# A change to a kernel

A Trainium2 kernel in raw Bass. Each change is traced through the code before it is run; then its result is given, and at the end why.

## The inputs

From the reference program:

~~~python
kernel_name = 'mk_prb_d1_jaxref_r4_0c5936'
_drawn_inputs = setup_inputs
def setup_inputs(seed: int=0):
    np.random.seed(seed)
    _w = jnp.asarray
    def _L0_attn_setup():
        import jax, jax.numpy as jnp
        import numpy as np
        HIDDEN = 512
        KEY = 512
        EPS = 1e-05
        key = jax.random.key(seed)
        k1, k2, k3 = jax.random.split(key, 3)
        B, S = (4, 512)
        x = jax.random.normal(k1, (B, S, HIDDEN), dtype=jnp.float32)
        bq = 1.0 / np.sqrt(HIDDEN)
        qkv = jax.random.uniform(k2, (HIDDEN, KEY * 3), minval=-bq, maxval=bq, dtype=jnp.float32)
        bo = 1.0 / np.sqrt(KEY)
        o_proj = jax.random.uniform(k3, (KEY, HIDDEN), minval=-bo, maxval=bo, dtype=jnp.float32)
        gamma = jnp.ones((HIDDEN,), dtype=jnp.float32)
        beta = jnp.zeros((HIDDEN,), dtype=jnp.float32)
        return {'x': x, 'qkv': qkv, 'o_proj': o_proj, 'gamma': gamma, 'beta': beta}
    _L0_attn_in = _L0_attn_setup()
    def _L0_ffn_setup():
        import jax, jax.numpy as jnp
        import numpy as np
        def _sparsify_2to4(h):
            B, S, I = h.shape
            g = h.reshape(B, S, I // 4, 4)
            a = jnp.abs(g)
            _, idx = jax.lax.top_k(a, 2)
            pos = jnp.arange(4)
            mask = (pos == idx[..., 0:1]) | (pos == idx[..., 1:2])
            return (g * mask.astype(g.dtype)).reshape(B, S, I)
        key = jax.random.key(seed)
        k1, k2, k3, k4 = jax.random.split(key, 4)
        B, S, H, I = (4, 512, 512, 2048)
        x = jax.random.normal(k1, (B, S, H), dtype=jnp.float32)
        w_gate = jax.random.normal(k2, (H, I), dtype=jnp.float32) / np.sqrt(H)
        w_up = jax.random.normal(k3, (H, I), dtype=jnp.float32) / np.sqrt(H)
        w_down = jax.random.normal(k4, (I, H), dtype=jnp.float32) / np.sqrt(I)
        return {'x': x, 'w_gate': w_gate, 'w_up': w_up, 'w_down': w_down}
    _L0_ffn_in = _L0_ffn_setup()
    _d = {'L0_attn_x': _L0_attn_in['x'], 'L0_attn_qkv': _L0_attn_in['qkv'], 'L0_attn_o_proj': _L0_attn_in['o_proj'], 'L0_attn_gamma': _L0_attn_in['gamma'], 'L0_attn_beta': _L0_attn_in['beta'], 'L0_ffn_w_gate': _L0_ffn_in['w_gate'], 'L0_ffn_w_up': _L0_ffn_in['w_up'], 'L0_ffn_w_down': _L0_ffn_in['w_down']}
    _x0 = _d['L0_attn_x']
    _d['L0_attn_x'] = jax.random.normal(jax.random.fold_in(jax.random.key(seed), 1), (1, 2048, 512), dtype=_x0.dtype)
    del _x0
    return _d
def setup_inputs(seed=0):
    import zlib
    import numpy as np
    out = dict(_drawn_inputs(seed))
    spreads = {'L0_attn_gamma': (1.0, 0.6), 'L0_attn_beta': (0.0, 0.526)}
    factors = {'L0_attn_qkv': 3.124, 'L0_attn_o_proj': 2.993}
    for name, (base, spread) in spreads.items():
        noise = np.random.default_rng([zlib.crc32(name.encode()), seed]).standard_normal(out[name].shape)
        drawn = base * np.exp(spread * noise) if base else spread * noise
        out[name] = jnp.asarray(drawn.astype(out[name].dtype))
    for name, factor in factors.items():
        out[name] = (out[name] * factor).astype(out[name].dtype)
    return out
~~~

## The kernel

This version passes the check below. Parts that the changes do not touch are left out, as marked.

~~~python
import concourse.bass as bass
from concourse import mybir
from contextlib import ExitStack
ALU = mybir.AluOpType
ACT = mybir.ActivationFunctionType
AX = mybir.AxisListType
F32 = mybir.dt.float32
F32R = mybir.dt.float32r
BF16 = mybir.dt.bfloat16
P = 128
W = 512
EPS = 1e-5
MASKED = -3.0e38
A11, A12, A22, S3, S1, S2, S4 = range(7)
B11, B21, B22, T1, T2, T3, T4 = range(7)
NOP = 7
def attention_ffn(nc, x, x_t, qkv_t, o_proj, gamma, beta, w_units, w_down, out):
    _, S, D = x.shape
    KT = D // P
    NT = S // P
    NCH = S // W
    TC = W // P
    G = 4
    NJ = w_down.shape[0] // (G * P)
    SCALE = float(D) ** -0.5
# ... lines 26 to 33 left out
    row_stats_dram = nc.dram_tensor("row_stats", (NCH, 4, TC, P), F32, kind="Internal").ap()
    xn_dram = nc.dram_tensor("xn_t", (NCH, KT, P, W), F32, kind="Internal").ap()
    resid_dram = nc.dram_tensor("resid", (NT, P, D), F32, kind="Internal").ap()
    NQ = 2 * NJ
    N_Q = 2 * NQ
    ND = N_Q
    wop_dram = nc.dram_tensor("w_operands", (NQ, P, 4 * 2 * NOP * P), F32, kind="Internal").ap()
    def fills(kind, n):
        return [(kind, n, k) for k in range(KT)]
# ... lines 43 to 57 left out
    before = {3: [z[1][0]]}
# ... lines 59 to 93 left out
    def key_tiles(i):
        return [range(g, min(g + TC, i + 1)) for g in range(0, i + 1, TC)]
    HEAD = 2
    turn_no, prod_no, split_no, group_no = {}, {}, {}, {}
    def groups_of(kind, i):
        ng = len(key_tiles(i))
        return range(0, min(HEAD, ng)) if kind == "head" else range(HEAD, ng)
# ... lines 101 to 103 left out
        elif kind in ("head", "attend"):
# ... lines 105 to 110 left out
        elif kind in ("qk_weight", "vo_weight", "z", "v"):
            prod_no[kind, n, k] = len(prod_no)
            split_no[kind, n, k] = len(split_no)
    PROD_RING, TURN_RING, PT_RING = 4, 3, 2
    with ExitStack() as ctx:
        def sem(name):
            return ctx.enter_context(nc.semaphore(name))
        KB = 1024
        base = (nc.sbuf_base + 31) // 32 * 32
        def at(name, offset, shape, dt):
            return nc.alloc_sbuf_tensor_at(name, shape, dt, offset=base + offset)
        bank = [ctx.enter_context(nc.psum_tensor(f"bank{b}", [P, W], F32)) for b in range(8)]
# ... lines 123 to 137 left out
        first_raw = at("first_raw", 144 * KB, [P, 2, G * W], F32)
        xw = [at(f"xw{i}", o * KB, [P, TC, D], F32) for i, o in enumerate((80, 120))]
        rows_wide = at("rows_wide", 88 * KB, [P, 4, TC, P], F32)
        spread = [at("spread0", 48 * KB, [P, 2, W], F32)] + [at(f"spread{c}", o * KB, [P, 4, W], F32) for c, o in ((1, 24), (2, 56), (3, 88))]
        X_hi = [at(f"X_hi{o}", 8 * o * KB, [P, 2, W], F32R) for o in range(NOP)]
        X_lo = [at(f"X_lo{o}", (8 * o + 4) * KB, [P, 2, W], F32R) for o in range(NOP)]
        X_raw = [at(f"X_raw{o}", (8 * o + 4) * KB, [P, 2, W], F32) for o in range(NOP)]
        beats_a, beats_b = at("beats_a", 160 * KB, [P, 2, W], BF16), at("beats_b", 162 * KB, [P, 2, W], BF16)
        beats_c, pair_sum = at("beats_c", 164 * KB, [P, 2, W], BF16), at("pair_sum", 166 * KB, [P, 2, W], BF16)
        wset = [at("wset0", 128 * KB, [P, 4, 2, NOP, P], F32R), at("wset1", 64 * KB, [P, 4, 2, NOP, P], F32R)]
        wsum = [at("wsum0", 128 * KB, [P, 4, 2, NOP, P], F32), at("wsum1", 64 * KB, [P, 4, 2, NOP, P], F32)]
        wsum_early = at("wsum_early", 160 * KB, [P, 4, NOP, P], F32)
        acc = at("acc", 96 * KB, [P, 2 * TC, D], F32)
        dw = at("dw", 112 * KB, [P, 2, 2, 2, D], F32R)
# ... lines 152 to 164 left out
        def small(name, cols, dt=F32):
            o = small_end[0]
            n = 1
            for c in cols:
                n *= c
            small_end[0] += (4 * n + 31) // 32 * 32
            return at(name, o, [P, *cols], dt)
# ... lines 172 to 199 left out
        prod_full, prod_hi, prod_free = sem("prod_full"), sem("prod_hi"), sem("prod_free")
        vec_step = sem("vec_step")
        max_ready, exp_ready, group_attended, rows_ready = sem("max_ready"), sem("exp_ready"), sem("group_attended"), sem("rows_ready")
        w_raw_loaded = [[sem(f"w_raw{i}_loaded{m}") for m in range(4)] for i in range(2)]
        w_step, w_summed, w_hi, w_op_ready = sem("w_step"), sem("w_summed"), sem("w_hi"), sem("w_op_ready")
        set_stored, set_loaded = [sem("set0_stored"), sem("set1_stored")], [sem("set0_loaded"), sem("set1_loaded")]
        X_loaded = [sem(f"X_loaded{o}") for o in (0, 1, 2)] + [sem("X_loaded_b12")]
        X_summed, X_hi_ready, X_ready = sem("X_summed"), sem("X_hi_ready"), sem("X_ready")
        dw_loaded, dw_hi, dw_ready = [sem("dw_loaded0"), sem("dw_loaded1")], sem("dw_hi"), sem("dw_ready")
        acc_loaded, out_stored = sem("acc_loaded"), sem("out_stored")
        full = [sem("gate_full"), sem("up_full")]
        kept = [sem("gate_kept"), sem("up_kept")]
        summed = [sem("gate_summed"), sem("up_summed")]
# ... lines 213 to 215 left out
        PICK = 11
        X_ORDER = (B11, B21, T2, T3, T1, B22, T4)
        F_P1, F_P2, F_P6, F_P7, F_P5, F_P3, F_P4, FILLS = 1, 2, 3, 4, 5, 6, 7, 7
        block = ctx.enter_context(nc.Block())
        def w_raw(m, k):
            return (raw if m < 2 else first_raw)[:, m % 2, k * W:(k + 1) * W]
        def sums_at(q, m):
            return wsum_early[:, m, :, :] if q == 1 else wsum[q % 2][:, m, 1, :, :]
        def sum_at(q, o):
            return wsum_early[:, :, o, :] if q == 1 else wsum[q % 2][:, :, 1, o, :]
        def row_over(c, row):
            src = row_bank[row][:].rearrange("p (o w) -> p o w", o=1) if c == 0 and row >= 2 else spread[c][:, row:row + 1, :]
            return src.broadcast_to((P, 2, W))
        def a_tile(n, r):
            return hid_a[(2 * n + r) % 6]
        def b_tile(n, r):
            return hid_b[(2 * n + r) % 8]
        def unit_of(d, r):
            n = 2 * (d // 2) + r // 2
            return a_tile(n, r % 2) if d % 2 == 0 else b_tile(n, r % 2)
        down_half = [*range(ND - 2), ND - 1, ND - 2]
        def dw_at(j):
            return dw if j < ND // 2 - 1 else dw_last
        def dw_raw_at(j):
            return dw_raw if j < ND // 2 - 1 else dw_last_raw
        def mag_at(i):
            return mag if i < ND - 2 else last_mag[i - (ND - 2)]
        def hs_hi_at(i):
            return hs_hi if i < ND - 2 else last_hi[i - (ND - 2)]
        def hs_lo_at(i):
            return hs_lo if i < ND - 2 else last_lo[i - (ND - 2)]
        def down_bank(i, t):
            return bank[((6, 7, 2, 3), (0, 1, 4, 5), (6, 7, 2, 3))[i - (ND - 3)][t] if i >= ND - 3 else 6 + (TC * i + t) % 2]
        def a_free(n):
            return G * (2 * ((n - 3) // 2) + 1) if n >= 3 else 0
        def b_free(n):
            return G * (2 * ((n - 4) // 2) + 2) if n >= 4 else 0
        @block.sync
        def _(sp):
# ... lines 255 to 263 left out
            def load_xt(c):
                for h in range(2):
                    sp.dma_start(xt_raw[c][h][:], xt_chunks[c][:, 2 * h:2 * h + 2, :]).then_inc(xt_loaded[c], 16)
# ... lines 267 to 270 left out
            def load_set(q):
                for m in range(4):
                    sp.dma_start(sums_at(q, m)[:, 0:4, :], w_units[4 * q + m]).then_inc(w_raw_loaded[q % 2][m], 16)
            def flat(q):
                return wset[q % 2][:].bitcast(F32).rearrange("p m h o i -> p (m h o i)")
            def store_set(q):
                sp.wait_ge(w_op_ready, 4 * q + 4)
                sp.dma_start(wop_dram[q], flat(q)).then_inc(set_stored[q % 2], 16)
            def load_made(n):
                q = n % NQ
                sp.wait_ge(set_stored[q % 2], 16 * (q // 2 + 1))
                sp.dma_start(flat(n), wop_dram[q]).then_inc(set_loaded[n % 2], 16)
            def load_X(p, o, k0, c):
                sp.dma_start(X_raw[o][:], xn_dram[c, k0:k0 + 2].rearrange("k p w -> p k w")).then_inc(X_loaded[3 if o == T3 else o], 16)
            def load_down(j):
                for h in range(2):
                    sp.dma_start(dw_raw_at(j)[:, h, 1, :, :], down_units[j % NJ, h]).then_inc(dw_loaded[h], 16)
            for kind, n, k in steps:
                if kind == "xw_load":
                    sp.wait_ge(stats_ready, n - 1)
# ... lines 291 to 305 left out
                elif kind == "xn_store":
                    for h in range(2):
                        sp.wait_ge(xn_ready[n], h + 1)
                        sp.dma_start(xn_dram[n, 2 * h:2 * h + 2].rearrange("k p w -> p k w"), xt_raw[n][h][:]).then_inc(xn_stored[n], 16)
                elif kind == "w_load":
                    sp.wait_ge(prod_full, prod_no["z", NCH - 1, KT - 1] + 1)
                    sp.wait_ge(prod_full, prod_no["v", NCH - 1, KT - 1] + 1)
                    load_set(0)
            sp.wait_ge(prod_full, len(prod_no))
            for c in (0, 1):
                sp.wait_ge(xn_stored[c], 32)
            load_X(0, B11, 0, 0)
            load_X(0, T3, 0, 1)
            load_X(0, B22, 2, 1)
            load_X(0, B21, 2, 0)
            load_set(1)
            store_set(0)
            sp.wait_ge(rows_ready, NT)
            sp.dma_start(resid_dram[NT - 1], rows[:, (NT - 1) % 2, :]).then_inc(resid_stored, 16)
            sp.wait_ge(group_attended, len(group_no))
            sp.wait_ge(resid_stored, 16 * NT)
            load_down(0)
            sp.dma_start(acc[:], resid_dram[0:2 * TC].rearrange("t p d -> p t d")).then_inc(acc_loaded, 16)
            for n in range(N_Q + 2):
                d = n - 2
                if n == NQ - 1:
                    for c in (2, 3):
                        sp.wait_ge(xn_stored[c], 32)
                    sp.wait_ge(full[1], FILLS * n + F_P1)
                    load_X(1, B11, 0, 2)
                    sp.wait_ge(full[1], FILLS * n + F_P7)
                    load_X(1, T3, 0, 3)
                    sp.wait_ge(full[1], FILLS * n + F_P3)
                    load_X(1, B22, 2, 3)
                    load_X(1, B21, 2, 2)
                if n + 2 < N_Q:
                    sp.wait_ge(full[1], FILLS * (n + 1))
                    if n + 2 < NQ:
                        sp.wait_ge(set_stored[n % 2], 16 * (n // 2 + 1))
                        load_set(n + 2)
                    else:
                        load_made(n + 2)
                if n + 1 < NQ:
                    store_set(n + 1)
                if d >= 0 and d % 2 == 1 and d + 1 < ND:
                    if d + 1 == ND - 2:
                        sp.wait_ge(full[1], FILLS * (N_Q - 1))
                    else:
                        sp.wait_ge(down_full, TC * (d + 1))
                    load_down((d + 1) // 2)
                if d >= 0 and d % NQ >= NQ - 2:
                    for t in range(TC):
                        tile = (down_half[d] % 2) * TC + t
                        sp.wait_ge(added, TC * d + t + 1)
                        sp.dma_start(out_tiles[(d // NQ) * 2 * TC + tile], acc[:, tile, :]).then_inc(out_stored, 16)
                    if d == NQ - 1:
                        sp.wait_ge(out_stored, 16 * 2 * TC)
# ... lines 363 to 375 left out
            def small_step(ins):
                nonlocal done
                done += 1
                ins.then_inc(pool_step, 1)
                pool.wait_ge(pool_step, done)
# ... lines 381 to 393 left out
        def _(pe):
            def three(dst, pairs, **flags):
                for n, ((l_hi, l_lo), (r_hi, r_lo)) in enumerate(pairs):
                    pe.matmul(dst, l_hi, r_hi, start=(n == 0 and flags.get("first", True)), stop=False)
                    pe.matmul(dst, l_hi, r_lo, start=False, stop=False)
                    last = pe.matmul(dst, l_lo, r_hi, start=False, stop=(n == len(pairs) - 1 and flags.get("last", True)))
                return last
            def bank_of_product(no):
                if no >= PROD_RING:
                    pe.wait_ge(prod_free, no - PROD_RING + 1)
                return prod_bank[no % PROD_RING]
            def cols(t, k, a, b):
                return t[0][:, k, a:b], t[1][:, k, a:b]
            def product(kind, n, k, lhs, a, rhs, width=W):
                no = prod_no[kind, n, k]
                three(bank_of_product(no)[:, 0:width], [(cols(lhs, q, a, a + P), cols(rhs, q, 0, width)) for q in range(KT)]
                      ).then_inc(prod_full, 1)
            def row_bank_free(no):
                if no < TURN_RING - 1:
                    pe.wait_ge(xh_scaled, 2)
                elif no == TURN_RING - 1:
                    pe.wait_ge(rows_kept, 2)
            def turn_rows(n):
                no = turn_no["row_turn", n]
                if no >= TURN_RING:
                    pe.wait_ge(turn_free, no - TURN_RING + 1)
                row_bank_free(no)
                pe.wait_ge(scale_ready, n + 1)
                pe.transpose(turn_bank[no % TURN_RING][0:4 * TC, 0:P], row_stat[:, n, :, :, :].rearrange("p v t o -> p (v t o)"),
                             ident[:]).then_inc(turn_full, 1)
            def turn_probs(n, g):
                no = turn_no["probs", n, g]
                dst_bank = turn_bank[no % TURN_RING]
                if no >= TURN_RING:
                    pe.wait_ge(turn_free, no - TURN_RING + 1)
                row_bank_free(no)
                for b, t in enumerate(key_tiles(n)[g]):
                    last = pe.transpose(dst_bank[:, b * P:(b + 1) * P], raw[:, n % 2, t * P:(t + 1) * P], ident[:])
                last.then_inc(turn_full, 1)
            def attend_group(n, g):
                keys, slot = key_tiles(n)[g], group_no[n, g] % PT_RING
                pe.wait_ge(turn_free, turn_no["probs", n, g] + 1)
                three(o_bank[:], [((pT_hi[:, slot, b * P:(b + 1) * P], pT_lo[:, slot, b * P:(b + 1) * P]),
                                   (v_hi[g][:, b, :], v_lo[g][:, b, :])) for b, t in enumerate(keys)],
                      first=(g == 0), last=(g == len(key_tiles(n)) - 1)).then_inc(group_attended, 1)
# ... lines 439 to 502 left out
            pe.wait_ge(turn_free, len(turn_no))
            def block_product(m, n, w_op, x_op, dst, first):
                for kt in range(2):
                    u = wset[n % 2][:, 2 * m + kt, :, w_op, :]
                    x_hi, x_lo = X_hi[x_op][:, kt, :], X_lo[x_op][:, kt, :]
                    pe.matmul(dst[:], u[:, 0, :], x_hi, start=(first and kt == 0), stop=False, skip_group_check=True)
                    pe.matmul(dst[:], u[:, 0, :], x_lo, start=False, stop=False, skip_group_check=True)
                    last = pe.matmul(dst[:], u[:, 1, :], x_hi, start=False, stop=(kt == 1), skip_group_check=True)
                last.then_inc(full[m], 1)
            def gate_up(n):
                X, Y, Z = bank[0:2], bank[2:4], bank[4:6]
                new_X = n % NQ == 0
                def X_wait(i):
                    if new_X:
                        pe.wait_ge(X_ready, NOP * (n // NQ) + i + 1)
                X_wait(0)
                if n < NQ:
                    pe.wait_ge(w_op_ready, 4 * n + 2)
                else:
                    pe.wait_ge(set_loaded[n % 2], 16 * ((n - NQ) // 2 + 1))
                if n:
                    pe.wait_ge(silu_ready, 4 * (n - 1) + 3)
                block_product(0, n, A11, B11, X[0], True)
                if n:
                    pe.wait_ge(hid_ready, 4 * (n - 1) + 3)
# ... lines 528 to 596 left out
        def _(act):
            def exponentials(n):
                act.wait_ge(max_ready, n + 1)
                probs = raw[:, n % 2, 0:(n + 1) * P]
                nc.scalar.activation(probs, probs, ACT.Exp, bias=neg_max[:, n % 2:n % 2 + 1], scale=SCALE,
                                     accum_out=row_sum[:, n:n + 1]).then_inc(exp_ready, 1)
            def probs_hi(n, g):
                no, gno = turn_no["probs", n, g], group_no[n, g]
                act.wait_ge(turn_full, no + 1)
                if gno >= PT_RING:
                    act.wait_ge(group_attended, gno - PT_RING + 1)
                width = len(key_tiles(n)[g]) * P
                nc.scalar.copy(pT_hi[:, gno % PT_RING, 0:width], turn_bank[no % TURN_RING][:, 0:width]).then_inc(turn_hi, 1)
            def operands_hi(q, m):
                act.wait_ge(w_summed, q + 1)
                if q == 1:
                    act.wait_ge(group_attended, len(group_no))
                nc.scalar.copy(wset[q % 2][:, m, 0, :, :], sums_at(q, m)).then_inc(w_hi, 1)
            def down_hi(j):
                for h in range(2):
                    act.wait_ge(dw_loaded[h], 16 * (j + 1))
                    nc.scalar.copy(dw_at(j)[:, h, 0, :, :], dw_raw_at(j)[:, h, 1, :, :]).then_inc(dw_hi, 1)
            def X_halves(p, some):
                for i in some:
                    o = X_ORDER[i]
                    if o in (B11, B21, B22):
                        act.wait_ge(X_loaded[o], 16 * (p + 1))
                    else:
                        act.wait_ge(X_summed, 4 * p + {T1: 1, T2: 2, T4: 3, T3: 4}[o])
                    if p:
                        act.wait_ge(full[1], FILLS * (NQ - 1) + i + 1)
                    nc.scalar.copy(X_hi[o][:], X_raw[o][:]).then_inc(X_hi_ready, 1)
            affines = 0
            exp_done = set()
            for kind, n, k in steps:
                if kind == "split":
                    act.wait_ge(w_loaded[n][k], 16)
                    nc.scalar.copy(turned[n][0][:, k, :], w_raw(n, k)).then_inc(w_hi_ready[n], 1)
                elif kind == "xh":
                    if (n, k) == (0, 0):
# ... lines 637 to 644 left out
                    if n == 3 and k == 0:
                        act.wait_ge(xn_stored[2], 32)
                    nc.scalar.copy(xT_hi[n][:, k, :], h).then_inc(xh_hi_ready, 1)
                elif kind == "x_turn" and k == 1:
                    act.wait_ge(rows_turned, 4)
                    for row in range(2):
                        nc.scalar.copy(spread[0][:, row, :], row_bank[row][:]).then_inc(rows_kept, 1)
                elif kind in ("qk_weight", "vo_weight", "z", "v"):
                    no = prod_no[kind, n, k]
# ... lines 654 to 657 left out
                    if (kind, n, k) == ("v", NCH - 1, 0):
                        act.wait_ge(xn_ready[n], 2)
                    nc.scalar.copy(dst[:, k, :], prod_bank[no % PROD_RING][:]).then_inc(prod_hi, 1)
                elif kind == "w_hi":
                    operands_hi(n, k)
                elif kind == "rows_store":
                    act.wait_ge(rows_ready, n + 1)
                    act.dma_start(resid_dram[n], rows[:, n % 2, :]).then_inc(resid_stored, 16)
                elif kind == "rows_load" and n >= 2:
                    act.wait_ge(resid_stored, 16 * (n - 1))
                    act.dma_start(rows[:, n % 2, :], x_tiles[n]).then_inc(rows_loaded[n % 2], 16)
                elif kind == "head":
                    for g in groups_of(kind, n):
                        probs_hi(n, g)
                    if n == NT - 1:
                        X_halves(0, range(2))
                elif kind == "attend":
                    for g in groups_of(kind, n):
                        probs_hi(n, g)
                        if g == HEAD and n + 1 < NT and n + 1 not in exp_done:
                            exp_done.add(n + 1)
                            exponentials(n + 1)
                elif kind == "exp":
                    if n not in exp_done:
                        exp_done.add(n)
                        exponentials(n)
            X_halves(0, range(2, NOP))
            def snapshot(m, n, fill, src, dst, wait_hid, wait_hs):
                act.wait_ge(full[m], FILLS * n + fill)
                if wait_hid:
                    act.wait_ge(hid_ready, wait_hid)
                if wait_hs:
                    act.wait_ge(hs_ready, wait_hs)
                nc.scalar.copy(dst[:], src[:]).then_inc(kept[m], 1)
            def magnitude(i, r):
                nc.scalar.activation(mag_at(i)[:, r, :], unit_of(down_half[i], r)[:], ACT.Abs).then_inc(mag_ready, 1)
            def kept_hi(i):
                for r in range(G):
                    act.wait_ge(picked, G * i + r + 1)
                    nc.scalar.copy(hs_hi_at(i)[:, r, :], unit_of(down_half[i], r)[:]).then_inc(hs_hi_ready, 1)
            def last_silu(n):
                act.wait_ge(summed[0], 2 * n + 2)
                nc.scalar.activation(g_sum[1][:], g_sum[1][:], ACT.Silu).then_inc(silu_ready, 1)
            def seeds(n):
                snapshot(0, n, F_P1, bank[0], bank[2], 4 * (n - 1) + 1 if n else 0, 0)
                snapshot(1, n, F_P1, bank[1], bank[3], 0, 0)
            def magnitudes(i):
                act.wait_ge(down_full, TC * i)
                for r in range(G):
                    if r % 2 == 0:
                        act.wait_ge(hid_ready, 4 * (2 * (i // 2) + r // 2 + 1))
                    magnitude(i, r)
            for n in range(N_Q):
# ... lines 711 to 714 left out
                else:
                    if i >= 0:
                        magnitudes(i)
                    seeds(n)
                act.wait_ge(full[0], FILLS * n + F_P2)
                nc.scalar.activation(g_sum[0][:], bank[2][:], ACT.Silu).then_inc(silu_ready, 1)
                early = n == 0 or 3 <= n < NQ - 1
# ... lines 722 to 742 left out
                nc.scalar.activation(g_sum[2][:], g_sum[2][:], ACT.Silu).then_inc(silu_ready, 1)
                act.wait_ge(full[0], FILLS * n + F_P3)
                if n:
                    act.wait_ge(hid_ready, 4 * (n - 1) + 3)
                nc.scalar.activation(g_sum[3][:], bank[0][:], ACT.Silu).then_inc(silu_ready, 1)
                if n < N_Q - 1:
                    last_silu(n)
                if n == 2:
                    for m in range(4):
                        operands_hi(n + 1, m)
                if n == NQ - 1:
                    X_halves(1, range(NOP))
            act.wait_ge(hid_ready, 4 * (N_Q - 1))
            act.wait_ge(full[1], FILLS * (N_Q - 1))
            magnitude(ND - 2, 0)
            magnitude(ND - 2, 1)
            act.wait_ge(hid_ready, 4 * (N_Q - 1) + 2)
            magnitude(ND - 2, 3)
            act.wait_ge(hid_ready, 4 * (N_Q - 1) + 3)
            magnitude(ND - 2, 2)
            act.wait_ge(full[1], FILLS * N_Q)
            for r in range(G - 1):
                magnitude(ND - 1, r)
# ... lines 766 to 771 left out
        def _(dve):
            made = [0]
            def step(ins):
                made[0] += 1
                ins.then_inc(vec_step, 1)
                return made[0]
            def probs_lo(n, g):
                no = turn_no["probs", n, g]
                width, slot = len(key_tiles(n)[g]) * P, group_no[n, g] % PT_RING
                dve.wait_ge(turn_hi, group_no[n, g] + 1)
                nc.vector.tensor_tensor(pT_lo[:, slot, 0:width], turn_bank[no % TURN_RING][:, 0:width], pT_hi[:, slot, 0:width].bitcast(F32),
                                        ALU.subtract).then_inc(turn_free, 1)
            def sums(q):
                s1, s2, s3, s4, a11, a12, a22 = (sum_at(q, o) for o in (S1, S2, S3, S4, A11, A12, A22))
                for m in range(4):
                    dve.wait_ge(w_raw_loaded[q % 2][m], 16 * (q // 2 + 1))
                nc.vector.tensor_tensor(s1, s3, a22, ALU.add).then_inc(w_step, 1)
                dve.wait_ge(w_step, 3 * q + 1)
                nc.vector.tensor_tensor(s2, s1, a11, ALU.subtract).then_inc(w_step, 1)
                nc.vector.tensor_tensor(s3, a11, s3, ALU.subtract).then_inc(w_step, 1)
                dve.wait_ge(w_step, 3 * q + 3)
                nc.vector.tensor_tensor(s4, a12, s2, ALU.subtract).then_inc(w_summed, 1)
            def operands_lo(q, m):
                dve.wait_ge(w_hi, 4 * q + m + 1)
                nc.vector.tensor_tensor(wset[q % 2][:, m, 1, :, :], sums_at(q, m), wset[q % 2][:, m, 0, :, :].bitcast(F32),
                                        ALU.subtract).then_inc(w_op_ready, 1)
            def down_lo(j):
                for h in range(2):
                    dve.wait_ge(dw_hi, 2 * j + h + 1)
                    nc.vector.tensor_tensor(dw_at(j)[:, h, 1, :, :], dw_raw_at(j)[:, h, 1, :, :], dw_at(j)[:, h, 0, :, :].bitcast(F32),
                                            ALU.subtract).then_inc(dw_ready, 1)
            def X_sum(p, dst, a, b):
                nc.vector.tensor_tensor(X_raw[dst][:], X_raw[a][:], X_raw[b][:], ALU.subtract).then_inc(X_summed, 1)
            def X_lo_half(p, i):
                o = X_ORDER[i]
                dve.wait_ge(X_hi_ready, NOP * p + i + 1)
                nc.vector.tensor_tensor(X_lo[o][:], X_raw[o][:], X_hi[o][:].bitcast(F32), ALU.subtract).then_inc(X_ready, 1)
            def X_first(p):
                dve.wait_ge(X_loaded[B11], 16 * (p + 1))
                dve.wait_ge(X_loaded[3], 16 * (p + 1))
                if p:
                    dve.wait_ge(full[1], FILLS * (NQ - 1) + F_P5)
                X_sum(p, T1, T3, B11)
            def X_second(p):
                dve.wait_ge(X_loaded[B22], 16 * (p + 1))
                dve.wait_ge(X_summed, 4 * p + 1)
                X_sum(p, T2, B22, T1)
            def X_third(p):
                dve.wait_ge(X_loaded[B21], 16 * (p + 1))
                dve.wait_ge(X_summed, 4 * p + 2)
                if p:
                    dve.wait_ge(full[1], FILLS * (NQ - 1) + F_P4)
                X_sum(p, T4, B21, T2)
            def X_fourth(p):
                X_sum(p, T3, B22, T3)
            for kind, n, k in steps:
                if kind == "split":
                    dve.wait_ge(w_hi_ready[n], k + 1)
                    nc.vector.tensor_tensor(turned[n][1][:, k, :], w_raw(n, k), turned[n][0][:, k, :].bitcast(F32),
                                            ALU.subtract).then_inc(w_ready[n], 1)
                elif kind == "stat":
                    if k == 0:
# ... lines 834 to 888 left out
                elif kind == "xh":
                    dve.wait_ge(xh_hi_ready, KT * n + k + 1)
                    nc.vector.tensor_tensor(xT_lo[n][:, k, :], xh_raw[n][:, k, :], xT_hi[n][:, k, :].bitcast(F32),
                                            ALU.subtract).then_inc(xh_ready, 1)
                elif kind in ("qk_weight", "vo_weight", "z", "v"):
                    no = prod_no[kind, n, k]
# ... lines 895 to 899 left out
                    nc.vector.tensor_tensor(dst_lo[:, k, :], prod_bank[no % PROD_RING][:], dst_hi[:, k, :].bitcast(F32),
                                            ALU.subtract).then_inc(prod_free, 1)
                elif kind == "scores":
                    groups, slot, parts = key_tiles(n), n % 2, 0
# ... lines 904 to 916 left out
                    diagonal = raw[:, slot, n * P:(n + 1) * P]
                    nc.vector.tensor_tensor(diagonal, src[:, full_w:full_w + P], causal[:], ALU.add).then_inc(prod_free, 1)
                    dve.wait_ge(prod_free, prod_no[kind, n, len(groups) - 1] + 1)
                    done = step(nc.vector.reduce_max(part_max[:, slot, parts:parts + 1], diagonal, AX.X))
# ... lines 921 to 925 left out
                elif kind == "head":
                    for g in groups_of(kind, n):
                        probs_lo(n, g)
                    inverse_made = step(nc.vector.reciprocal(inv_sum[:, n:n + 1], row_sum[:, n:n + 1]))
                elif kind == "attend":
                    if n == NT - 1:
                        X_first(0)
                        X_second(0)
                    for g in groups_of(kind, n):
                        probs_lo(n, g)
                        if n == NT - 1 and g == HEAD:
                            X_third(0)
                            X_fourth(0)
                    if n == NT - 1:
                        dve.wait_ge(X_summed, 4)
                        for i in range(4):
                            X_lo_half(0, i)
                        sums(1)
                        for i in range(4, NOP):
                            X_lo_half(0, i)
                elif kind == "rows":
                    slot = n % 2
# ... lines 948 to 953 left out
                    nc.vector.scalar_tensor_tensor(out=rows[:, slot, :], in0=o_bank[:], scalar=inv_sum[:, n:n + 1],
                                                   in1=rows[:, slot, :], op0=ALU.mult, op1=ALU.add).then_inc(rows_ready, 1)
            def add_sum(m, n, src, fill, dst, snaps):
                dve.wait_ge(full[m], FILLS * n + fill)
                dve.wait_ge(kept[m], 3 * n + snaps)
                nc.vector.tensor_tensor(dst[:], src[:], dst[:], ALU.add).then_inc(summed[m], 1)
            def first_hidden(n):
                dve.wait_ge(silu_ready, 4 * n + 1)
                dve.wait_ge(full[1], FILLS * n + F_P2)
                if a_free(n):
                    dve.wait_ge(hs_ready, a_free(n))
                nc.vector.tensor_tensor(a_tile(n, 0)[:], g_sum[0][:], bank[3][:], ALU.mult).then_inc(hid_ready, 1)
            def hidden(n, result, sums, silu, up):
                dve.wait_ge(silu_ready, 4 * n + result)
                if sums:
                    dve.wait_ge(summed[1], 2 * n + sums)
                nc.vector.tensor_tensor(up[:], silu[:], up[:], ALU.mult).then_inc(hid_ready, 1)
            def add_down(i, t):
                no, d = TC * i + t, down_half[i]
                tile = (d % 2) * TC + t
                if i % NQ < 2 and t == 0:
                    dve.wait_ge(acc_loaded, 16 * (i // NQ + 1))
                if i == ND - 2:
                    dve.wait_ge(added, no - TC + 1)
                dve.wait_ge(down_full, no + 1)
                nc.vector.tensor_tensor(acc[:, tile, :], down_bank(i, t)[:], acc[:, tile, :], ALU.add).then_inc(added, 1)
            def first_beats(i):
                dve.wait_ge(mag_ready, G * (i + 1))
                m = mag_at(i)
                nc.vector.tensor_tensor(beats_a[:], m[:, 0:G:2, :], m[:, 1:G:2, :], ALU.is_ge).then_inc(pick_step, 1)
                nc.vector.tensor_tensor(beats_b[:], m[:, 0:2, :], m[:, 2:4, :], ALU.is_ge).then_inc(pick_step, 1)
            def last_beats(i):
                m = mag_at(i)
                nc.vector.tensor_tensor(beats_c[:, 0, :], m[:, 0, :], m[:, 3, :], ALU.is_ge).then_inc(pick_step, 1)
                nc.vector.tensor_tensor(beats_c[:, 1, :], m[:, 1, :], m[:, 2, :], ALU.is_ge).then_inc(pick_step, 1)
            def count_beats(i):
# ... lines 990 to 996 left out
                nc.vector.tensor_tensor(pair_sum[:, 0, :], pair_sum[:, 0, :], beats_a[:, 0, :], ALU.add).then_inc(pick_step, 1)
                nc.vector.tensor_tensor(pair_sum[:, 1, :], pair_sum[:, 1, :], beats_a[:, 0, :], ALU.subtract).then_inc(pick_step, 1)
                nc.vector.tensor_tensor(beats_b[:, 0, :], beats_a[:, 1, :], beats_b[:, 0, :], ALU.subtract).then_inc(pick_step, 1)
                nc.vector.tensor_tensor(beats_b[:, 1, :], beats_b[:, 1, :], beats_a[:, 1, :], ALU.add).then_inc(pick_step, 1)
                dve.wait_ge(pick_step, picks + PICK)
            def keep(i, r):
                wins, bound, rule = ((pair_sum[:, 0, :], 2.0, ALU.is_ge), (pair_sum[:, 1, :], 1.0, ALU.is_ge),
                                     (beats_b[:, 0, :], 0.0, ALU.is_ge), (beats_b[:, 1, :], 1.0, ALU.is_le))[r]
                h = unit_of(down_half[i], r)
                nc.vector.scalar_tensor_tensor(out=h[:], in0=wins, scalar=bound, in1=h[:], op0=rule, op1=ALU.mult).then_inc(picked, 1)
            def kept_lo(i, r):
                dve.wait_ge(hs_hi_ready, G * i + r + 1)
                nc.vector.tensor_tensor(hs_lo_at(i)[r][:], unit_of(down_half[i], r)[:], hs_hi_at(i)[:, r, :].bitcast(F32),
                                        ALU.subtract).then_inc(hs_ready, 1)
            def last_block(n):
                add_sum(0, n, bank[4], F_P4, g_sum[1], 3)
                add_sum(1, n, bank[5], F_P4, a_tile(n, 1), 3)
                hidden(n, 4, 2, g_sum[1], a_tile(n, 1))
            for n in range(N_Q):
# ... lines 1016 to 1022 left out
                    count_beats(i)
                    keep(i, 0)
                    keep(i, 1)
                if n == 0:
                    operands_lo(1, 0)
                    operands_lo(1, 1)
                elif n <= 2:
                    sums(n + 1)
                if n == 1:
                    for m in range(4):
                        operands_lo(2, m)
                if n >= 4 and n % 2 == 0:
                    down_lo(n // 2 - 1)
                elif n == N_Q - 1:
                    down_lo(ND // 2 - 1)
                add_sum(0, n, bank[4], F_P7, g_sum[2], 3)
                add_sum(1, n, bank[5], F_P7, b_tile(n, 1), 3)
                if n == 0:
                    operands_lo(1, 2)
                    operands_lo(1, 3)
                if picks:
                    keep(i, 2)
# ... lines 1045 to 1048 left out
                if picks:
                    kept_lo(i, 2)
                    kept_lo(i, 3)
                dve.wait_ge(full[1], FILLS * n + F_P3)
                dve.wait_ge(silu_ready, 4 * n + 3)
                if b_free(n):
# ... lines 1055 to 1057 left out
                nc.vector.tensor_tensor(b_tile(n, 0)[:], g_sum[3][:], bank[1][:], ALU.mult).then_inc(hid_ready, 1)
                if n < N_Q - 1:
                    last_block(n)
                if n == 1:
                    down_lo(0)
                if n == NQ - 1:
                    X_first(1)
                    add_down(i, 0)
                    X_second(1)
                    X_third(1)
                    add_down(i, 1)
                    X_fourth(1)
                    dve.wait_ge(X_summed, 8)
                    X_lo_half(1, 0)
                    add_down(i, 2)
                    X_lo_half(1, 1)
                    X_lo_half(1, 2)
                    add_down(i, 3)
                    for o in range(3, NOP):
                        X_lo_half(1, o)
                elif picks and n < NQ - 1:
                    operands_lo(n + 1, 0)
                    operands_lo(n + 1, 1)
                    add_down(i, 0)
                    operands_lo(n + 1, 2)
                    operands_lo(n + 1, 3)
                    add_down(i, 1)
                    add_down(i, 2)
                    if n + 2 < NQ:
                        sums(n + 2)
                    add_down(i, 3)
                elif picks and n < N_Q - 1:
# ... lines 1090 to 1118 left out
INPUTS = ["L0_attn_x", "x_t", "L0_attn_qkv", "L0_attn_o_proj", "L0_attn_gamma", "L0_attn_beta",
          "w_units", "L0_ffn_w_down"]
def kernel(**inputs):
# ... lines 1122 to 1126 left out
    def unit_blocks(w):
        blocks = w.reshape(2, 2, P, 4, P, 2, 2).transpose(3, 5, 1, 2, 6, 0, 4)
        return np.stack([blocks[:, :, :, :, 0, 0], blocks[:, :, :, :, 0, 1], blocks[:, :, :, :, 1, 1], blocks[:, :, :, :, 1, 0]], axis=4)
# ... lines 1130 to 1142 left out
    for name in INPUTS:
        a = np.ascontiguousarray(laid[name])
        arrays[name] = a
        args.append(nc.dram_tensor(name, a.shape, mybir.dt.from_np(a.dtype), kind="ExternalInput").ap())
    result = nc.dram_tensor("result", x.shape, F32, kind="ExternalOutput").ap()
# ... lines 1148 to 1151 left out
~~~

## The check

Each version is built for the chip and then run in the instruction-level simulator with its race detector on. The run must end, and the outputs must be finite and agree with the reference within bounds. A version can fail by a data race, a semaphore race, a deadlock, NaN or inf, wrong values, a read of memory that it has not written, or a refusal by the build. The simulator fills memory that was never written with NaN and refuses most reads of bytes that still belong to an earlier tile.

## Change 1, to the kernel above

~~~diff
--- before.py
+++ after.py
@@ -141,6 +141,7 @@
         spread = [at("spread0", 48 * KB, [P, 2, W], F32)] + [at(f"spread{c}", o * KB, [P, 4, W], F32) for c, o in ((1, 24), (2, 56), (3, 88))]
         X_hi = [at(f"X_hi{o}", 8 * o * KB, [P, 2, W], F32R) for o in range(NOP)]
         X_lo = [at(f"X_lo{o}", (8 * o + 4) * KB, [P, 2, W], F32R) for o in range(NOP)]
+        b12_apart, b22_apart, t1_apart = (at(name, 8 * o * KB, [P, 2, W], F32) for name, o in (("b12_apart", B11), ("b22_apart", T2), ("t1_apart", T3)))
         X_raw = [at(f"X_raw{o}", (8 * o + 4) * KB, [P, 2, W], F32) for o in range(NOP)]
         beats_a, beats_b = at("beats_a", 160 * KB, [P, 2, W], BF16), at("beats_b", 162 * KB, [P, 2, W], BF16)
         beats_c, pair_sum = at("beats_c", 164 * KB, [P, 2, W], BF16), at("pair_sum", 166 * KB, [P, 2, W], BF16)
@@ -203,7 +204,8 @@
         w_raw_loaded = [[sem(f"w_raw{i}_loaded{m}") for m in range(4)] for i in range(2)]
         w_step, w_summed, w_hi, w_op_ready = sem("w_step"), sem("w_summed"), sem("w_hi"), sem("w_op_ready")
         set_stored, set_loaded = [sem("set0_stored"), sem("set1_stored")], [sem("set0_loaded"), sem("set1_loaded")]
-        X_loaded = [sem(f"X_loaded{o}") for o in (0, 1, 2)] + [sem("X_loaded_b12")]
+        X_loaded = [sem(f"X_loaded{o}") for o in (0, 1, 2)]
+        b12_loaded, b22_loaded = sem("b12_loaded"), sem("b22_loaded")
         X_summed, X_hi_ready, X_ready = sem("X_summed"), sem("X_hi_ready"), sem("X_ready")
         dw_loaded, dw_hi, dw_ready = [sem("dw_loaded0"), sem("dw_loaded1")], sem("dw_hi"), sem("dw_ready")
         acc_loaded, out_stored = sem("acc_loaded"), sem("out_stored")
@@ -226,6 +228,8 @@
         def row_over(c, row):
             src = row_bank[row][:].rearrange("p (o w) -> p o w", o=1) if c == 0 and row >= 2 else spread[c][:, row:row + 1, :]
             return src.broadcast_to((P, 2, W))
+        def X_order(p):
+            return X_ORDER if p == 0 else (B11, B21, T2, T1, T3, B22, T4)
         def a_tile(n, r):
             return hid_a[(2 * n + r) % 6]
         def b_tile(n, r):
@@ -280,8 +284,8 @@
                 q = n % NQ
                 sp.wait_ge(set_stored[q % 2], 16 * (q // 2 + 1))
                 sp.dma_start(flat(n), wop_dram[q]).then_inc(set_loaded[n % 2], 16)
-            def load_X(p, o, k0, c):
-                sp.dma_start(X_raw[o][:], xn_dram[c, k0:k0 + 2].rearrange("k p w -> p k w")).then_inc(X_loaded[3 if o == T3 else o], 16)
+            def load_X(dst, loaded, k0, c):
+                sp.dma_start(dst[:], xn_dram[c, k0:k0 + 2].rearrange("k p w -> p k w")).then_inc(loaded, 16)
             def load_down(j):
                 for h in range(2):
                     sp.dma_start(dw_raw_at(j)[:, h, 1, :, :], down_units[j % NJ, h]).then_inc(dw_loaded[h], 16)
@@ -314,10 +318,10 @@
             sp.wait_ge(prod_full, len(prod_no))
             for c in (0, 1):
                 sp.wait_ge(xn_stored[c], 32)
-            load_X(0, B11, 0, 0)
-            load_X(0, T3, 0, 1)
-            load_X(0, B22, 2, 1)
-            load_X(0, B21, 2, 0)
+            load_X(X_raw[B11], X_loaded[B11], 0, 0)
+            load_X(X_raw[T3], b12_loaded, 0, 1)
+            load_X(X_raw[B22], X_loaded[B22], 2, 1)
+            load_X(X_raw[B21], X_loaded[B21], 2, 0)
             load_set(1)
             store_set(0)
             sp.wait_ge(rows_ready, NT)
@@ -332,12 +336,14 @@
                     for c in (2, 3):
                         sp.wait_ge(xn_stored[c], 32)
                     sp.wait_ge(full[1], FILLS * n + F_P1)
-                    load_X(1, B11, 0, 2)
-                    sp.wait_ge(full[1], FILLS * n + F_P7)
-                    load_X(1, T3, 0, 3)
+                    load_X(X_raw[B11], X_loaded[B11], 0, 2)
+                    load_X(b12_apart, b12_loaded, 0, 3)
+                    sp.wait_ge(full[1], FILLS * n + F_P2)
+                    load_X(X_raw[B21], X_loaded[B21], 2, 2)
+                    sp.wait_ge(full[1], FILLS * n + F_P6)
+                    load_X(b22_apart, b22_loaded, 2, 3)
                     sp.wait_ge(full[1], FILLS * n + F_P3)
-                    load_X(1, B22, 2, 3)
-                    load_X(1, B21, 2, 2)
+                    load_X(X_raw[B22], X_loaded[B22], 2, 3)
                 if n + 2 < N_Q:
                     sp.wait_ge(full[1], FILLS * (n + 1))
                     if n + 2 < NQ:
@@ -514,7 +520,7 @@
                 new_X = n % NQ == 0
                 def X_wait(i):
                     if new_X:
-                        pe.wait_ge(X_ready, NOP * (n // NQ) + i + 1)
+                        pe.wait_ge(X_ready, NOP * (n // NQ) + X_order(n // NQ).index(X_ORDER[i]) + 1)
                 X_wait(0)
                 if n < NQ:
                     pe.wait_ge(w_op_ready, 4 * n + 2)
@@ -617,15 +623,19 @@
                     act.wait_ge(dw_loaded[h], 16 * (j + 1))
                     nc.scalar.copy(dw_at(j)[:, h, 0, :, :], dw_raw_at(j)[:, h, 1, :, :]).then_inc(dw_hi, 1)
             def X_halves(p, some):
-                for i in some:
-                    o = X_ORDER[i]
+                for o in some:
+                    i = X_ORDER.index(o)
                     if o in (B11, B21, B22):
                         act.wait_ge(X_loaded[o], 16 * (p + 1))
                     else:
-                        act.wait_ge(X_summed, 4 * p + {T1: 1, T2: 2, T4: 3, T3: 4}[o])
+                        act.wait_ge(X_summed, 4 * p + {T1: 1, T2: 2, T4: (3, 4)[p], T3: (4, 3)[p]}[o])
                     if p:
                         act.wait_ge(full[1], FILLS * (NQ - 1) + i + 1)
-                    nc.scalar.copy(X_hi[o][:], X_raw[o][:]).then_inc(X_hi_ready, 1)
+                        if o in (B11, T2):
+                            act.wait_ge(X_summed, 4 + 3)
+                        elif o == T3:
+                            act.wait_ge(X_ready, NOP + X_order(1).index(T1) + 1)
+                    nc.scalar.copy(X_hi[o][:], (t1_apart if p and o == T1 else X_raw[o])[:]).then_inc(X_hi_ready, 1)
             affines = 0
             exp_done = set()
             for kind, n, k in steps:
@@ -670,7 +680,7 @@
                     for g in groups_of(kind, n):
                         probs_hi(n, g)
                     if n == NT - 1:
-                        X_halves(0, range(2))
+                        X_halves(0, X_ORDER[0:2])
                 elif kind == "attend":
                     for g in groups_of(kind, n):
                         probs_hi(n, g)
@@ -681,7 +691,7 @@
                     if n not in exp_done:
                         exp_done.add(n)
                         exponentials(n)
-            X_halves(0, range(2, NOP))
+            X_halves(0, X_ORDER[2:NOP])
             def snapshot(m, n, fill, src, dst, wait_hid, wait_hs):
                 act.wait_ge(full[m], FILLS * n + fill)
                 if wait_hid:
@@ -751,7 +761,7 @@
                     for m in range(4):
                         operands_hi(n + 1, m)
                 if n == NQ - 1:
-                    X_halves(1, range(NOP))
+                    X_halves(1, X_order(1))
             act.wait_ge(hid_ready, 4 * (N_Q - 1))
             act.wait_ge(full[1], FILLS * (N_Q - 1))
             magnitude(ND - 2, 0)
@@ -800,30 +810,42 @@
                     dve.wait_ge(dw_hi, 2 * j + h + 1)
                     nc.vector.tensor_tensor(dw_at(j)[:, h, 1, :, :], dw_raw_at(j)[:, h, 1, :, :], dw_at(j)[:, h, 0, :, :].bitcast(F32),
                                             ALU.subtract).then_inc(dw_ready, 1)
-            def X_sum(p, dst, a, b):
-                nc.vector.tensor_tensor(X_raw[dst][:], X_raw[a][:], X_raw[b][:], ALU.subtract).then_inc(X_summed, 1)
+            def X_sum(dst, a, b):
+                nc.vector.tensor_tensor(dst[:], a[:], b[:], ALU.subtract).then_inc(X_summed, 1)
             def X_lo_half(p, i):
-                o = X_ORDER[i]
+                o = X_order(p)[i]
                 dve.wait_ge(X_hi_ready, NOP * p + i + 1)
-                nc.vector.tensor_tensor(X_lo[o][:], X_raw[o][:], X_hi[o][:].bitcast(F32), ALU.subtract).then_inc(X_ready, 1)
-            def X_first(p):
-                dve.wait_ge(X_loaded[B11], 16 * (p + 1))
-                dve.wait_ge(X_loaded[3], 16 * (p + 1))
-                if p:
-                    dve.wait_ge(full[1], FILLS * (NQ - 1) + F_P5)
-                X_sum(p, T1, T3, B11)
-            def X_second(p):
-                dve.wait_ge(X_loaded[B22], 16 * (p + 1))
-                dve.wait_ge(X_summed, 4 * p + 1)
-                X_sum(p, T2, B22, T1)
-            def X_third(p):
-                dve.wait_ge(X_loaded[B21], 16 * (p + 1))
-                dve.wait_ge(X_summed, 4 * p + 2)
-                if p:
-                    dve.wait_ge(full[1], FILLS * (NQ - 1) + F_P4)
-                X_sum(p, T4, B21, T2)
-            def X_fourth(p):
-                X_sum(p, T3, B22, T3)
+                src = t1_apart if p and o == T1 else X_raw[o]
+                nc.vector.tensor_tensor(X_lo[o][:], src[:], X_hi[o][:].bitcast(F32), ALU.subtract).then_inc(X_ready, 1)
+            def X_first():
+                dve.wait_ge(X_loaded[B11], 16)
+                dve.wait_ge(b12_loaded, 16)
+                X_sum(X_raw[T1], X_raw[T3], X_raw[B11])
+            def X_second():
+                dve.wait_ge(X_loaded[B22], 16)
+                dve.wait_ge(X_summed, 1)
+                X_sum(X_raw[T2], X_raw[B22], X_raw[T1])
+            def X_third():
+                dve.wait_ge(X_loaded[B21], 16)
+                dve.wait_ge(X_summed, 2)
+                X_sum(X_raw[T4], X_raw[B21], X_raw[T2])
+            def X_fourth():
+                X_sum(X_raw[T3], X_raw[B22], X_raw[T3])
+            def second_T1():
+                dve.wait_ge(X_loaded[B11], 32)
+                dve.wait_ge(b12_loaded, 32)
+                dve.wait_ge(full[1], FILLS * (NQ - 1) + F_P7)
+                X_sum(t1_apart, b12_apart, X_raw[B11])
+            def second_T2_T3():
+                dve.wait_ge(b22_loaded, 16)
+                dve.wait_ge(X_summed, 4 + 1)
+                X_sum(X_raw[T2], b22_apart, t1_apart)
+                X_sum(X_raw[T3], b22_apart, b12_apart)
+            def second_T4():
+                dve.wait_ge(X_loaded[B21], 32)
+                dve.wait_ge(X_summed, 4 + 2)
+                dve.wait_ge(full[1], FILLS * (NQ - 1) + F_P4)
+                X_sum(X_raw[T4], X_raw[B21], X_raw[T2])
             for kind, n, k in steps:
                 if kind == "split":
                     dve.wait_ge(w_hi_ready[n], k + 1)
@@ -929,13 +951,13 @@
                     inverse_made = step(nc.vector.reciprocal(inv_sum[:, n:n + 1], row_sum[:, n:n + 1]))
                 elif kind == "attend":
                     if n == NT - 1:
-                        X_first(0)
-                        X_second(0)
+                        X_first()
+                        X_second()
                     for g in groups_of(kind, n):
                         probs_lo(n, g)
                         if n == NT - 1 and g == HEAD:
-                            X_third(0)
-                            X_fourth(0)
+                            X_third()
+                            X_fourth()
                     if n == NT - 1:
                         dve.wait_ge(X_summed, 4)
                         for i in range(4):
@@ -1026,7 +1048,7 @@
                 if n == 0:
                     operands_lo(1, 0)
                     operands_lo(1, 1)
-                elif n <= 2:
+                elif n == 1:
                     sums(n + 1)
                 if n == 1:
                     for m in range(4):
@@ -1035,6 +1057,9 @@
                     down_lo(n // 2 - 1)
                 elif n == N_Q - 1:
                     down_lo(ND // 2 - 1)
+                if n == NQ - 1:
+                    second_T1()
+                    second_T2_T3()
                 add_sum(0, n, bank[4], F_P7, g_sum[2], 3)
                 add_sum(1, n, bank[5], F_P7, b_tile(n, 1), 3)
                 if n == 0:
@@ -1061,20 +1086,27 @@
                 if n == 1:
                     down_lo(0)
                 if n == NQ - 1:
-                    X_first(1)
+                    X_lo_half(1, 0)
                     add_down(i, 0)
-                    X_second(1)
-                    X_third(1)
+                    X_lo_half(1, 1)
+                    second_T4()
+                    X_lo_half(1, 2)
                     add_down(i, 1)
-                    X_fourth(1)
-                    dve.wait_ge(X_summed, 8)
-                    X_lo_half(1, 0)
+                    X_lo_half(1, 3)
+                    X_lo_half(1, 4)
                     add_down(i, 2)
-                    X_lo_half(1, 1)
-                    X_lo_half(1, 2)
+                    X_lo_half(1, 5)
+                    X_lo_half(1, 6)
                     add_down(i, 3)
-                    for o in range(3, NOP):
-                        X_lo_half(1, o)
+                elif n == 2:
+                    add_down(i, 0)
+                    sums(n + 1)
+                    add_down(i, 1)
+                    for m in range(4):
+                        operands_lo(n + 1, m)
+                    add_down(i, 2)
+                    sums(n + 2)
+                    add_down(i, 3)
                 elif picks and n < NQ - 1:
                     operands_lo(n + 1, 0)
                     operands_lo(n + 1, 1)
~~~

### Trace

1. The hunks in order.
- New tensors `b12_apart`, `b22_apart`, `t1_apart`, 4 KiB per partition, at 8·B11 = 0 KB, 8·T2 = 32 KB and 8·T3 = 40 KB.
- `X_loaded[3]` becomes `b12_loaded`; `b22_loaded` is new.
- `X_order(p)`: for pass 1 it is (B11, B21, T2, T1, T3, B22, T4).
- `load_X` takes a destination and a semaphore; the pass 0 calls are rewritten; the pass 1 loads at n = NQ-1 are reordered.
- `X_wait` in the PE maps through `X_order`.
- `X_halves` iterates over operands, with new waits, and reads `t1_apart` for T1.
- `X_sum`, `X_lo_half` and the sum functions are rewritten; `second_T1`, `second_T2_T3`, `second_T4` are new.
- `sums(3)` moves from the middle of n = 2 to its end; a new `elif n == 2` branch holds it.
- At n = NQ-1 the DVE order of sums, low halves and `add_down` changes, and `dve.wait_ge(X_summed, 8)` goes.

2. Constants: D = 512, S = 2048, NJ = 4, NQ = 8, N_Q = 16, FILLS = 7. B11..T4 are 0..6. `X_hi[o]` lies at 8o KB, and `X_lo[o]` and `X_raw[o]` both at 8o+4 KB. So `b12_apart` is the memory of `X_hi[B11]`, `b22_apart` of `X_hi[T2]`, `t1_apart` of `X_hi[T3]`. No space is added.

3. Do the pass 1 loads overwrite live operands? At n = 7, `full[1]` at 50 means P1 is done, which frees `X_hi[B11]` and `X_lo[B11]`; both first loads land there. 51 frees B21, 52 frees T2 for `b22_apart`, 55 frees B22. Each load follows the fill that last used its bytes. Closed by the four `sp.wait_ge(full[1], ...)` lines.

4. Do the early sums wait enough? `second_T1` waits X_loaded[B11] ≥ 32, b12_loaded ≥ 32 and full[1] ≥ 53, and P7 is the last use of T3, whose high half `t1_apart` occupies. `second_T2_T3` waits b22_loaded ≥ 16 and X_summed ≥ 5, then writes `X_raw[T2]` (free at 52) and `X_raw[T3]` (free at 53). X_summed becomes 6, then 7. The algebra matches pass 0: T1 = B12-B11, T2 = B22-T1, T3 = B22-B12.

5. Does ScalarE overwrite the apart tensors too soon? For B11 and T2 it waits X_summed ≥ 7, after every read of `b12_apart` and `b22_apart`. For T3 it waits X_ready ≥ 7+3+1 = 11, which is the low half of T1, the last reader of `t1_apart`. T4 waits X_summed ≥ 8. T1's high half waits X_summed ≥ 5 and fill 54. For B21 the only waits are X_loaded[B21] ≥ 32 and full[1] ≥ 51. Nothing there refers to a sum; step 7 takes that up.

6. Do the PE waits match the new order? For T3 (i = 3) the index in `X_order(1)` is 4, so X_ready ≥ 12; for T1 (i = 4) it is 3, so ≥ 11. DVE increments in `X_order(1)`, so these counts name the right halves.

7. What does `second_T4` read? The DVE sequence is `X_lo_half(1, 0)`, `add_down(i, 0)`, `X_lo_half(1, 1)`, `second_T4()`, `X_lo_half(1, 2)`. `X_order(1)[1]` is B21. So `X_lo_half(1, 1)` writes `X_lo[B21]` at 12 KB, and `X_raw[B21]` is the same 12 KB. The next instruction is `X_sum(X_raw[T4], X_raw[B21], X_raw[T2])`, which reads those 12 KB. In pass 0 `X_third()` runs before any low half, and the removed pass 1 code also placed `X_third(1)` before `X_lo_half(1, 0)`.

8. Is the write at least ordered with this read? The three waits in `second_T4` are X_loaded[B21] ≥ 32, X_summed ≥ 6 and full[1] ≥ 56. The first two were met earlier. `last_block(7)`, issued before, already waited full[0] and full[1] for F_P4, that is 56. None counts the `X_ready` increment of `X_lo_half(1, 1)`, which would be 9. The Trainium skill's Vector engine page states that the drain between two DVE operations does not make a same-engine read-after-write safe, and that AWS's compiler treats one as needing a semaphore. Program order therefore gives no completion. Elsewhere this code does wait on its own DVE semaphores, as in `dve.wait_ge(w_step, 3 * q + 1)`. This is an unordered write and read of one buffer on every schedule.

9. Does it also give wrong values? If the write lands first, T4 = lo(B21) - T2 instead of B21 - T2, and P4 of every unit in pass 1 is wrong. That would be finite and large. That result is not meant.

10. The same spot again: `X_lo_half(1, 2)` overwrites `X_raw[T2]`, which `second_T4` has just read. Its wait, X_hi_ready ≥ 10, depends on X_summed ≥ 7, not 8. The removed `dve.wait_ge(X_summed, 8)` had covered this write after read.

11. Can the n = 2 branch deadlock? `add_down(i, 0)` now precedes `operands_lo(3, ...)`. In the old code at n = 7, `add_down(i, 0)` preceded every low half that gate_up(8) needs, so the down products there come ahead of the next unit. `sums(3)` needs load_set(3), issued by SP at its n = 1 after fills 14 and set_stored[1] ≥ 16. ScalarE's `operands_hi(3, m)` waits w_summed ≥ 4, and `last_silu(2)` before it is fed by `last_block(2)`, already issued. The body of `down` is left out, but no printed line makes a cycle.

12. Can the n = 7 waits deadlock? `second_T1` needs fill 53, which the following `add_sum(0, n, bank[4], F_P7, ...)` needs as well. The SP loads before it need fills 50 to 52 only. No cycle.

13. Weighing: the loads, apart tensors and wait counts close. The fault is `X_lo_half(1, 1)` before `second_T4()`. It is a same-engine write and read with no semaphore between them, present on every run, so the race detector should meet it during the run, ahead of the comparison that would show the wrong T4. If the detector treated DVE order as sufficient, the outcome would be wrong values.

Verdict before the run: it fails with a data race (chance of passing: 3 in 100).

### Result

The version failed with a data race.

~~~text
RaceCondition: Single-core race (core 0)
READ(X_raw1_113) without proper synchronization with prior op WRITE(X_lo1_103) which is DVE instruction #636, but this READ is only synchronized with DVE instructions through #632.
Prior Instruction I-7283 : DVE TensorTensor wait:S[X_hi_ready]>=9 out=[dt.float32r@X_lo1_103_set:[[1024, 128], [1, 1024]]] in=[dt.float32@X_raw1_113_set:[[1024, 128], [1, 1024]], dt.float32@X_hi1_96_set:[[1024, 128], [1, 1024]]] op=AluOpType.subtract  update:S[X_ready]++1
Current Instruction I-7287 : DVE TensorTensor wait:S[up_full]>=56 out=[dt.float32@X_raw6_118_set:[[1024, 128], [1, 1024]]] in=[dt.float32@X_raw1_113_set:[[1024, 128], [1, 1024]], dt.float32@X_raw4_116_set:[[1024, 128], [1, 1024]]] op=AluOpType.subtract  update:S[X_summed]++1
Prior Instruction Traceback:
  File 
~~~

## Trying a fix

Steps 7 and 8 found this: I-7283, DVE #636, is `X_lo_half(1, 1)`; I-7287 is `second_T4()`, synchronized only through #632. T4 must precede that low half. Waiting for `X_summed` 8 between them also orders step 10's overwrite of T2.

~~~diff
--- before.py
+++ after.py
@@ -1089,6 +1089,7 @@
                     X_lo_half(1, 0)
                     add_down(i, 0)
+                    second_T4()
+                    dve.wait_ge(X_summed, 8)
                     X_lo_half(1, 1)
-                    second_T4()
                     X_lo_half(1, 2)
                     add_down(i, 1)
~~~

T4 now reads the loaded B21 and the summed T2, and both low halves overwrite them only after its completion. The four pass 1 sums take `X_summed` from 4 to exactly 8, and `second_T4` depends on no pass 1 half, so the wait adds no cycle. The remaining risk is a fault later in the run that the race hid, such as another order among the apart tensors; their printed counts close. Chance of passing: 88 in 100.

The patched version passed the check.

The run confirms that forming T4 ahead of B21's low half clears the race with correct values; the patched version was not run on a chip. It cures the fault. No run tested the added `dve.wait_ge(X_summed, 8)` alone. Given up are the change's placing of that low half ahead of `second_T4()` and running on without this wait. The sum could also stand before `X_lo_half(1, 0)`.

## Why change 1 failed

The rule that decides is the code's own aliasing: `X_lo[o]` and `X_raw[o]` are both placed at `(8 * o + 4) * KB`, so every sum that reads a raw operand has to come before its low half. Before the change, `X_third(1)` and the wait for all sums stood ahead of the low halves. A chip would be harmed (not run): even perfect program order computes T4 from the low half of B21.

The trace in hindsight. The verdict before the run was right, and steps 7 and 8 decided it. One detail is false, in step 12: `second_T1` waits `full[1]` for 53, while `add_sum(0, n, bank[4], F_P7, ...)` waits `full[0]`; the later line that needs the same fill is `add_sum(1, n, bank[5], F_P7, ...)`. The verdict does not rest on it.

Step 10 named a second hazard, `X_lo_half(1, 2)` overwriting `X_raw[T2]` after `second_T4` reads it. The message does not report it, and the patch restores the wait that covered it. Step 11 rested partly on the left-out body of `down`. The pass of the patched version settles its deadlock doubt and that of step 12 for the simulator.

To carry over. When a change reorders in-place conversions on one engine, list every read that still needs the raw value, under each name at that address, and check that all of them are issued before the overwrite and are covered by a wait or an explicit drain, not by issue order alone. A wait on another producer's semaphore does not order a read after an earlier write of the same engine, unless the increment that it counts itself comes after that write.
